# A change to a kernel

A Trainium2 kernel in raw Bass. Each change is traced through the code before it is run; then its result is given, and at the end why.

## The inputs

From the reference program:

~~~python
kernel_name = 'mk_flamingo_gated_d1_seqx_r4_bb9a1c'
~~~

The reference program's inputs, by name, type and shape:

~~~text
x: float32 [4, 1024, 256]
ctx_1024: float32 [4, 154, 256]
mask_BxS2_bk0: bool [4, 154]
g_xattn: float32 [1]
g_ffn: float32 [1]
L0_xattn_rms_scale: float32 [256]
L0_xattn_q_w: float32 [4, 256, 64]
L0_xattn_kv_w: float32 [2, 1, 256, 64]
L0_xattn_out_w: float32 [4, 64, 256]
L0_ffn_W1: float32 [1024, 256]
L0_ffn_b1: float32 [1024]
L0_ffn_W2: float32 [256, 1024]
L0_ffn_b2: float32 [256]
~~~

## The kernel

This version passes the check below. Parts that the changes do not touch are left out, as marked.

~~~python
from contextlib import ExitStack
import numpy as np
import concourse.bass as bass
from concourse import mybir
F32 = mybir.dt.float32
F32R = mybir.dt.float32r
U8 = mybir.dt.uint8
ALU = mybir.AluOpType
ACT = mybir.ActivationFunctionType
AX = mybir.AxisListType
P = 128
LN_EPS = 1e-5
# ... lines 13 to 15 left out
def flamingo_block(nc, x, ctx_main, ctx_tail, mask, gates, rms_scale, wq, wk, wv, wo, w1t, b1, w2t, b2,
                   rope_q_cos, rope_q_sin, rope_k_cos, rope_k_sin, ident, out):
    B, T, D = x.shape
    H = wo.shape[1]
    C = wo.shape[0]
    S = mask.shape[1]
    F = w1t.shape[1]
    KD = D // P
    NT = 4
    GT = NT * P
    NG = B * T // GT
    NF = F // P
    TAIL = S - P
    TP = 32
    HP = H // 2
    CT = B + 1
    assert H * TP == P and B * TP == P and 2 * C == P and NG == 2 * B and KD == 2
    x_g = x.rearrange("b (h t p) d -> (b h) p t d", h=2, t=NT)
    out_g = out.rearrange("b (h t p) d -> (b h) p t d", h=2, t=NT)
    with ExitStack() as ctx:
        def sb(name, shape, dt=F32):
            return ctx.enter_context(nc.sbuf_tensor(name, shape, dt))
        def sem(name):
            return ctx.enter_context(nc.semaphore(name))
        ident_sb = sb("ident_sb", [P, P])
# ... lines 41 to 43 left out
        gate = sb("gate", [P, 2])
# ... lines 45 to 48 left out
        scale_raw = sb("scale_raw", [P, KD])
        scale1 = sb("scale1", [P, KD])
        wq_hi = sb("wq_hi", [P, KD, H * C], F32R)
        wq_lo = sb("wq_lo", [P, KD, H * C], F32R)
        wkv_raw = sb("wkv_raw", [P, KD, 3, C])
        wkv_s = sb("wkv_s", [P, KD, 3, C])
        wo_raw = sb("wo_raw", [P, H, D])
        w_tern = [sb("w1_tern", [P, KD * F], F32R), sb("w2_tern", [P, NF * D], F32R)]
# ... lines 57 to 59 left out
        b1_sb = sb("b1_sb", [P, NF])
        b2_gated = sb("b2_gated", [P, D])
        mask_u8 = sb("mask_u8", [P, B, S], U8)
        mask_bias = sb("mask_bias", [P, B, S])
        mask_now = sb("mask_now", [P, S])
# ... lines 65 to 72 left out
        vw_hi = sb("vw_hi", [P, B, H + 1, D], F32R)
        vw_lo = sb("vw_lo", [P, B, H + 1, D], F32R)
        x_sb = [sb(f"x_sb{p}", [P, NT, D]) for p in range(2)]
        bn1 = sb("bn1", [P, NT, 6])
        mv1 = sb("mv1", [P, NT, 2])
        ve1 = sb("ve1", [P, NT])
        r1 = sb("r1", [P, NT])
        xn = sb("xn", [P, NT, D])
        xnT_hi = sb("xnT_hi", [P, KD, GT], F32R)
        xnT_lo = sb("xnT_lo", [P, KD, GT], F32R)
        q_cos = [sb(f"q_cos{j}", [P, D]) for j in range(2)]
        q_sin = [sb(f"q_sin{j}", [P, D]) for j in range(2)]
        qT_hi = [sb(f"qT_hi{j}", [P, HP, P], F32R) for j in range(2)]
        qT_lo = [sb(f"qT_lo{j}", [P, HP, P], F32R) for j in range(2)]
# ... lines 87 to 90 left out
        pT_hi = [sb(f"pT_hi{j}", [P, H + 1, P], F32R) for j in range(2)]
        pT_lo = [sb(f"pT_lo{j}", [P, H + 1, P], F32R) for j in range(2)]
# ... lines 93 to 96 left out
        x1nT_hi = sb("x1nT_hi", [P, KD, GT], F32R)
        x1nT_lo = sb("x1nT_lo", [P, KD, GT], F32R)
        prob = [sb(f"prob{t}", [P, H, S]) for t in range(NT)]
        prob_tail = sb("prob_tail", [P, NT, H, TP])
        x1_both = sb("x1_both", [P, 2 * NT * D])
        x1 = [x1_both[:, NT * D * p:NT * D * (p + 1)].rearrange("p (t d) -> p t d", t=NT) for p in range(2)]
        x1n = xn
        h_all = sb("h_all", [P, 4 * GT])
        h_act = [h_all[:, GT * j:GT * (j + 1)] for j in range(4)]
        hT_hi = sb("hT_hi", [P, NF, GT], F32R)
        hT_lo = sb("hT_lo", [P, NF, GT], F32R)
# ... lines 108 to 113 left out
        w2_raw = sb("w2_raw", [P, NF * D])
        of_x1, of_w2 = Borrow(x1_both), Borrow(w2_raw)
        of_hi = Borrow(hT_hi[:].rearrange("p c t -> p (c t)"))
        of_lo = Borrow(hT_lo[:].rearrange("p c t -> p (c t)"))
        ctx_flat = of_w2.take(CT * D)
        ctx_sb = ctx_flat.rearrange("p (t d) -> p t d", t=CT)
        ctx_nT = ctx_flat.rearrange("p (k s) -> p k s", k=KD)
        k_rot = of_w2.take(CT * P).rearrange("p (t j c) -> p t j c", t=CT, j=2)
        ctx_n = of_x1.take(CT * D).rearrange("p (t d) -> p t d", t=CT)
        b2_raw = of_x1.take(D)
        k_a, k_b = (s_neg[j][:].rearrange("p h s -> p (h s)")[:, 0:CT * C].rearrange("p (t j c) -> p t j c", t=CT, j=2)
                    for j in range(2))
        wq_s = prob[0][:].rearrange("p h s -> p (h s)")[:, 0:KD * H * C].rearrange("p (k n) -> p k n", k=KD)
        wq_raw = of_x1.take(KD * H * C).rearrange("p (k n) -> p k n", k=KD)
# ... lines 128 to 130 left out
        w_abs = of_lo.take(KD * F)
        wo_hi = of_lo.take(H * D).rearrange("p (h d) -> p h d", h=H)
        wo_lo = of_lo.take(H * D).rearrange("p (h d) -> p h d", h=H)
        w_raw = [h_all, w2_raw]
        w_low = x1_both[:, NT * D:]
        def psum(name):
            return [ctx.enter_context(nc.psum_tensor(f"{name}{j}", [P, 512], F32)) for j in range(2)]
        ps_t, ps_m, ps_s, ps_h = psum("ps_t"), psum("ps_m"), psum("ps_s"), psum("ps_h")
        ctx_in, tab_in, wkv_in, wq_in, wo_in, w_in, gate_in, mask_in, b2_in, ident_in, rope_in = (
            sem(n) for n in ("ctx_in", "tab_in", "wkv_in", "wq_in", "wo_in", "w_in", "gate_in", "mask_in",
                             "b2_in", "ident_in", "rope_in"))
        x_in = [sem("x_in0"), sem("x_in1")]
        out_done = [sem("out_done0"), sem("out_done1")]
        const_set, ctx_zeroed, zeros_set, gate_set = (
            sem(n) for n in ("const_set", "ctx_zeroed", "zeros_set", "gate_set"))
        ctx_bn_done, ctx_stats, ctx_ms_done, ctx_rstd, ctx_normed, ctxT_filled, ctxT_copied = (
            sem(n) for n in ("ctx_bn_done", "ctx_stats", "ctx_ms_done", "ctx_rstd", "ctx_normed",
                             "ctxT_filled", "ctxT_copied"))
        scale1_set, wkv_scaled, wq_scaled, wq_hi_set, wq_set, wo_hi_set, wo_set = (
            sem(n) for n in ("scale1_set", "wkv_scaled", "wq_scaled", "wq_hi_set", "wq_set", "wo_hi_set", "wo_set"))
        k_filled, k_products, k_rotated, kT_filled, kk_hi_set, kk_set = (
            sem(n) for n in ("k_filled", "k_products", "k_rotated", "kT_filled", "kk_hi_set", "kk_set"))
        v_filled, v_hi_set, v_set, v_tail_set, vw_filled, vw_hi_set, vw_set = (
            sem(n) for n in ("v_filled", "v_hi_set", "v_set", "v_tail_set", "vw_filled", "vw_hi_set", "vw_set"))
        w_summed, w_total, w_scaled, w_thr_set, w_low_set, w_set, b2_set, mask_f_set, mask_now_set = (
            sem(n) for n in ("w_summed", "w_total", "w_scaled", "w_thr_set", "w_low_set", "w_set", "b2_set",
                             "mask_f_set", "mask_now_set"))
# ... lines 158 to 191 stand in the diff
            step(1, 1, 0)
            with eng.Fori(1, B - 1, 1) as b:
                step(b * 2, 0, b)
                step(b * 2 + 1, 1, b)
            for i in range(NG - 2, NG + 2):
                step(i, i % 2, i // 2)
        VW = [(b, h) for b in range(B) for h in (0, 2, None)]
        vw_banks = [ps_h[0], ps_h[1], ps_s[0], ps_s[1]]
        def vw_slot(dst, b, h):
            if h is None:
                return dst[:, b, H, :], slice(0, D)
            return dst[:, b, h:h + 2, :].rearrange("p a d -> p (a d)"), slice(0, 2 * D)
        def kk_parts(dst, rows, col):
            main = ps_s[0][rows, :].rearrange("p (b s) -> p b s", b=B)
            tails = ps_s[1][rows, 0:P].rearrange("p (b s) -> p b s", b=B)[:, :, 0:TAIL]
            return [(dst[rows, :, col:col + P], main), (dst[rows, :, col + P:col + S], tails)]
        block = ctx.enter_context(nc.Block())
        @block.sync
        def _(sp):
            sp.dma_start(ctx_sb[:, 0:B, :], ctx_main.rearrange("b p d -> p b d")).then_inc(ctx_in, 16)
            sp.wait_ge(ctx_zeroed, 1)
            for b in range(B):
                sp.dma_start(ctx_sb[TP * b:TP * b + TAIL, B, :], ctx_tail[b]).then_inc(ctx_in, 16)
            sp.dma_start(x_sb[0][:], x_g[0]).then_inc(x_in[0], 16)
            sp.dma_start(rq_cos[:], rope_q_cos).then_inc(rope_in, 16)
            sp.dma_start(rq_sin[:], rope_q_sin).then_inc(rope_in, 16)
            sp.dma_start(x_sb[1][:], x_g[1]).then_inc(x_in[1], 16)
            sp.dma_start(b1_sb[:], b1).then_inc(w_in, 16)
            sp.dma_start(w_raw[0][:].rearrange("p (k f) -> p k f", k=KD),
                         w1t.rearrange("(k p) f -> p k f", p=P)).then_inc(w_in, 16)
            sp.wait_ge(v_filled, 2)
            sp.wait_ge(kT_filled, 2)
            sp.dma_start(w_raw[1][:].rearrange("p (k f) -> p k f", k=NF),
                         w2t.rearrange("(k p) d -> p k d", p=P)).then_inc(w_in, 16)
# ... lines 226 to 232 stand in the diff
                    sp.dma_start(x_sb[p][:], x_g[i + 2]).then_inc(x_in[p], 16)
            loop(sp, step, lambda: None)
            for p in range(2):
                sp.wait_ge(out_done[p], 16 * B)
        @block.gpsimd
        def _(pool):
# ... lines 239 to 253 left out
            def rstd(ve, r, var_sem, rstd_sem, i):
                pool.wait_ge(var_sem, i + 1)
                pool.tensor_tensor(r[:], ve[:], neghalf[:, 0:NT], ALU.pow).then_inc(rstd_sem, 1)
            rstd(ve1, r1, ln1_var, ln1_rstd, 0)
            pool.memset(prob_tail[:], 0.0).then_inc(zeros_set, 1)
# ... lines 259 to 268 left out
            def step(i, p, b):
                att, nxt, f1, _ = has(i)
                def add_b2():
                    if f1:
                        pool.wait_ge(x1n_done, i * NT)
                        if isinstance(i, int) and i == 1:
                            pool.wait_ge(b2_set, 1)
                        b2s = b2_gated[:].rearrange("p (a d) -> p a d", a=1).to_broadcast([P, NT, D])
                        pool.tensor_tensor(x1[1 - p], x1[1 - p], b2s, ALU.add).then_inc(y_base, 1)
                if not att:
# ... lines 279 to 285 stand in the diff
                    pool.wait_ge(inv_done, i * NT + (t + 1))
                    inv = p_inv[:, t, :].rearrange("p (h a) -> p h a", a=1)
                    main, tail = prob[t][:, :, 0:P], prob[t][:, :, P:S]
                    pool.tensor_tensor(main, main, inv.to_broadcast([P, H, P]), ALU.mult)
                    pool.tensor_tensor(prob_tail[:, t, :, 0:TAIL], tail, inv.to_broadcast([P, H, TAIL]),
# ... lines 291 to 305 stand in the diff
        def _(act):
            act.dma_start(ident_sb[:], ident).then_inc(ident_in, 16)
            act.dma_start(scale_raw[:], rms_scale).then_inc(wkv_in, 16)
            act.dma_start(wkv_raw[:, :, 0, :], wk.rearrange("(k p) c -> p k c", p=P)).then_inc(wkv_in, 16)
# ... lines 310 to 317 left out
            nc.scalar.activation(gate[:], gate_raw[:], ACT.Tanh).then_inc(gate_set, 1)
            act.wait_ge(wo_in, 32)
            nc.scalar.activation(wo_hi[:], wo_raw[:], ACT.Copy).then_inc(wo_hi_set, 1)
            for k in range(KD):
                act.wait_ge(ctxT_filled, k + 1)
                nc.scalar.activation(ctx_nT[:, k, 0:B * P], ps_s[k][:], ACT.Copy).then_inc(ctxT_copied, 1)
            act.wait_ge(ctxT_filled, 3)
            nc.scalar.activation(ctx_nT[:, :, B * P:], ps_h[0][:, 0:KD * P].rearrange("p (k s) -> p k s", k=KD),
                                 ACT.Copy).then_inc(ctxT_copied, 1)
            def hi_part(n, dst, src):
# ... lines 328 to 334 stand in the diff
                nc.scalar.activation(v_tmp[C:P, cols], ps[C:P], ACT.Copy).then_inc(v_hi_set, 1)
            act.wait_ge(kT_filled, 2)
            act.wait_ge(zeros_set, 3)
            for half in range(2):
                rows = slice(C * half, C * (half + 1))
                for dst, src in kk_parts(kk_hi, rows, S * half):
                    nc.scalar.activation(dst, src, ACT.Copy).then_inc(kk_hi_set, 1)
            for n, (b, h) in enumerate(VW):
                act.wait_ge(vw_filled, n + 1)
                dst, cols = vw_slot(vw_hi, b, h)
                nc.scalar.activation(dst, vw_banks[n % 4][:, cols], ACT.Copy, scale=gate[:, 0:1]).then_inc(vw_hi_set, 1)
            act.wait_ge(w_in, 16 * 3)
            for m in range(2):
                if m:
                    act.wait_ge(w_summed, m)
                nc.scalar.activation(w_abs[:], w_raw[m][:, :], ACT.Abs, accum_out=w_sums[:, m:m + 1]).then_inc(w_summed, 1)
# ... lines 351 to 357 stand in the diff
                        e = nc.scalar.activation(prob[t][:, h, :], s_neg[t % 2][:, h, :], ACT.Exp,
                                                 bias=s_min[t % 2][:, h:h + 1], scale=-1.0,
                                                 accum_out=p_sum[:, t, h:h + 1])
                    e.then_inc(exp_done, 1)
# ... lines 362 to 411 stand in the diff
            dve.wait_ge(ctx_in, 16 * (B + 1))
            for t in range(CT):
                dve.bn_stats(ctx_bn[:, t, :], ctx_sb[:, t, :]).then_inc(ctx_bn_done, 1)
# ... lines 415 to 418 left out
            def sums1(i, p, b):
                dve.wait_ge(x_in[p], b * 16 + 16)
                for t in range(NT):
                    dve.bn_stats(bn1[:, t, :], x_sb[p][:, t, :]).then_inc(bn1_done, 1)
# ... lines 423 to 428 left out
            def variances1(i):
                variances(i, bn1, mv1, ln1_stats, ve1, ln1_var, 1.0 + RMS_EPS, LN_EPS * RMS_EPS)
            def variances2(i):
                variances(i, bn2, mv2, ln2_stats, ve2, ln2_var, 1.0, LN_EPS)
            def norm1(i, p):
                dve.wait_ge(ln1_rstd, i + 1)
                for t in range(NT):
                    dve.tensor_scalar(xn[:, t, :], x_sb[p][:, t, :], mv1[:, t, 0:1], r1[:, t:t + 1],
                                      ALU.subtract, ALU.mult).then_inc(xn_done, 1)
            def lo_part(n, dst, src, hi):
                dve.wait_ge(t_hi, n + 1)
                dve.tensor_tensor(dst, src, hi, ALU.subtract).then_inc(t_lo, 1)
# ... lines 441 to 443 left out
            for k in range(KD):
# ... lines 445 to 449 left out
            sums1(0, 0, 0)
            dve.wait_ge(bn1_done, NT)
            variances1(0)
            dve.wait_ge(wq_in, 16)
            for k in range(KD):
                dve.tensor_scalar(wq_s[:, k], wq_raw[:, k], scale1[:, k:k + 1], None, ALU.mult).then_inc(wq_scaled, 1)
            dve.wait_ge(wq_scaled, KD)
# ... lines 457 to 459 left out
            norm1(0, 0)
            dve.wait_ge(k_filled, 1)
            dve.wait_ge(tab_in, 32)
            kps = ps_h[1][:, 0:CT * C].rearrange("p (t j c) -> p t j c", t=CT, j=2)
# ... lines 464 to 466 left out
                                  ALU.mult).then_inc(k_products, 1)
            dve.wait_ge(k_products, 4)
            for j in range(2):
# ... lines 470 to 476 stand in the diff
            dve.wait_ge(kk_hi_set, 4)
            for half in range(2):
                rows = slice(C * half, C * (half + 1))
                for (dst, src), (hi, _) in zip(kk_parts(kk_lo, rows, S * half), kk_parts(kk_hi, rows, S * half)):
                    dve.tensor_tensor(dst, src, hi, ALU.subtract).then_inc(kk_set, 1)
            dve.wait_ge(mask_in, 16)
            dve.tensor_scalar(mask_bias[:], mask_u8[:], MASK_FILL, -MASK_FILL, ALU.mult, ALU.add).then_inc(mask_f_set, 1)
            dve.wait_ge(gate_set, 1)
            dve.wait_ge(b2_in, 16)
            dve.tensor_scalar(b2_gated[:], b2_raw, gate[:, 1:2], None, ALU.mult).then_inc(b2_set, 1)
            for n, (b, h) in enumerate(VW):
                dve.wait_ge(vw_hi_set, n + 1)
                hi, cols = vw_slot(vw_hi, b, h)
                dve.scalar_tensor_tensor(vw_slot(vw_lo, b, h)[0], vw_banks[n % 4][:, cols], gate[:, 0:1], hi,
# ... lines 491 to 493 left out
            def ternary():
                dve.wait_ge(w_total, 1)
                dve.tensor_scalar(w_scale[:], ps_h[0][:, 0:2], 1.0 / (D * F), 1e-8, ALU.mult,
# ... lines 497 to 501 left out
                for n in range(4):
                    m, cols = n // 2, slice(n % 2 * NT * D, (n % 2 + 1) * NT * D)
# ... lines 504 to 508 left out
                    dve.scalar_tensor_tensor(w_tern[m][:, cols], w_raw[m][:, cols], w_thr[:, 0, m:m + 1], w_low,
                                             ALU.is_gt, ALU.subtract).then_inc(w_set, 1)
            def step(i, p, b):
# ... lines 512 to 520 stand in the diff
                                      q.rearrange("p (a c) -> p a c", a=2 * H), cos, ALU.mult)
                    sin = rq_sin[:, pos].rearrange("p (a j) c -> p a j c", a=1).to_broadcast([P, H, 2, C // 2])
                    dve.tensor_tensor(q_sin[t % 2][:].rearrange("p (h j c) -> p h j c", h=H, j=2)[:, :, ::-1, :],
# ... lines 524 to 531 stand in the diff
                    dve.tensor_tensor(s[:, 0, :], ps_s[0][:, 0:S], mask_now[:], ALU.add).then_inc(s_first, 1)
                    for h in range(1, H):
                        dve.tensor_tensor_reduce(
                            s[:, h, :], ps_s[h // 2][:, S * (h % 2):S * (h % 2 + 1)], mask_now[:],
                            1.0, 3.4e38, ALU.add, ALU.min, least[:, h:h + 1])
                    dve.wait_ge(s_first, i * NT + (t + 1))
                    dve.tensor_reduce(least[:, 0:1], s[:, 0, :], AX.X, ALU.min).then_inc(s_masked, 1)
                def inverse(t):
                    dve.wait_ge(exp_done, i * NT + (t + 1))
                    dve.reciprocal(p_inv[:, t, :], p_sum[:, t, :]).then_inc(inv_done, 1)
# ... lines 542 to 564 stand in the diff
                def split_h(c):
                    if not f1:
# ... lines 567 to 645 stand in the diff
        def _(pe):
            def products(dst, pairs):
                for n, (lhs, rhs) in enumerate(pairs):
                    m = pe.matmul(dst, lhs, rhs, start=(n == 0), stop=(n == len(pairs) - 1))
                return m
            def transposed_tiles(n, dst, src, k):
                if not (isinstance(n, int) and n < 2):
                    pe.wait_ge(t_lo, n - 1)
                for t in range(NT):
                    m = pe.transpose(dst[:, P * t:P * (t + 1)], src[:, t, P * k:P * (k + 1)], ident_sb[:])
                m.then_inc(t_filled, 1)
            pe.wait_ge(ident_in, 16)
            pe.wait_ge(ctx_normed, CT)
            for k in range(KD):
                for t in range(B):
                    m = pe.transpose(ps_s[k][:, P * t:P * (t + 1)], ctx_n[:, t, P * k:P * (k + 1)], ident_sb[:])
                m.then_inc(ctxT_filled, 1)
            for k in range(KD):
                m = pe.transpose(ps_h[0][:, P * k:P * (k + 1)], ctx_n[:, B, P * k:P * (k + 1)], ident_sb[:])
# ... lines 665 to 671 stand in the diff
                m = products(ps_h[1][:, C * t:C * (t + 1)],
                             [(ctx_nT[:, k, P * t:P * (t + 1)], wkv_s[:, k, 0, :]) for k in range(KD)])
            m.then_inc(k_filled, 1)
            for cols, dst in ((slice(0, B * P), ps_m[0][:]), (slice(B * P, CT * P), ps_m[1][:, 0:P])):
                products(dst, [(wkv_s[:, k, 1:3, :].rearrange("p a c -> p (a c)"), ctx_nT[:, k, cols])
                               for k in range(KD)]).then_inc(v_filled, 1)
            pe.wait_ge(k_rotated, 2)
            for t in range(CT):
                dst = ps_s[0][:, P * t:P * (t + 1)] if t < B else ps_s[1][:, 0:P]
                m = pe.transpose(dst, k_rot[:, t].rearrange("p j c -> p (j c)"), ident_sb[:])
# ... lines 682 to 699 left out
            def sum_weights():
                pe.wait_ge(w_summed, 2)
                pe.wait_ge(const_set, 2)
                pe.matmul(ps_h[0][:, 0:2], ones_sb[:], w_sums[:], start=True, stop=True).then_inc(w_total, 1)
# ... lines 704 to 718 stand in the diff
                                   for a, w in ((xnT_hi, wq_hi), (xnT_hi, wq_lo), (xnT_lo, wq_hi))]
                             ).then_inc(m_filled, 1)
# ... lines 721 to 737 stand in the diff
                        m = products(ps_s[a][:, 0:2 * S],
                                     [(qT_hi[t % 2][:, a, :], kk_hi[:, b, :]), (qT_hi[t % 2][:, a, :], kk_lo[:, b, :]),
                                      (qT_lo[t % 2][:, a, :], kk_hi[:, b, :])])
                    m.then_inc(s_filled, 1)
                def p_T(t):
# ... lines 743 to 759 stand in the diff
                                   for a, w in ((hi, vw_hi), (hi, vw_lo), (lo, vw_hi))]).then_inc(m_filled, 1)
                def x1_T():
# ... lines 762 to 773 stand in the diff
                        pe.wait_ge(h_gelu, i * NF + (c - 1 - NF))
                    w = w_tern[0][:].rearrange("p (k f) -> p k f", k=KD)
                    products(ps_h[c % 2][:], [(w[:, k, P * c:P * (c + 1)], a[:, k, :]) for k in range(KD)
                                              for a in (x1nT_hi, x1nT_lo)]).then_inc(h_filled, 1)
                def ffn_out(t):
                    if not y:
                        return
                    if t == 0:
                        pe.wait_ge(h_split, i * NF - NF)
                    w = w_tern[1][:].rearrange("p (c d) -> p c d", c=NF)
# ... lines 784 to 793 stand in the diff
                q_T(1)
                scores(0)
                q(2)
                ffn_out(2)
# ... lines 798 to 825 stand in the diff
def _rotation(positions, half):
    timescale = np.float32(MAX_WAVELENGTH) ** (np.float32(1.0 / half) * np.arange(half, dtype=np.float32))
    angle = positions.astype(np.float32)[..., None] / timescale.astype(np.float32)
    return np.cos(angle).astype(np.float32), np.sin(angle).astype(np.float32)
def kernel(x, ctx_1024, mask_BxS2_bk0, g_xattn, g_ffn, L0_xattn_rms_scale, L0_xattn_q_w, L0_xattn_kv_w,
# ... lines 831 to 835 left out
    B, T, D = x.shape
    S = memory.shape[1]
    H, _, C = q_w.shape
    p, half = np.arange(P), C // 2
    q_cos, q_sin = _rotation(S + p[:, None] + P * np.arange(T // P)[None, :], half)
# ... lines 841 to 843 left out
    tables = {
        "rope_q_cos": q_cos, "rope_q_sin": np.stack([q_sin, -q_sin], 2),
# ... lines 846 to 848 left out
    arrays = {
# ... lines 850 to 853 left out
        "rms_scale": np.asarray(L0_xattn_rms_scale).reshape(D // P, P).T,
        "wq": q_w.transpose(1, 0, 2).reshape(D, H * C),
# ... lines 856 to 863 left out
    args = {name: nc.dram_tensor(f"in_{name}", a.shape, mybir.dt.from_np(a.dtype), kind="ExternalInput").ap()
            for name, a in arrays.items()}
    out = nc.dram_tensor("out_x", x.shape, F32, kind="ExternalOutput").ap()
# ... lines 867 to 869 left out
~~~

## The check

Each version is built for the chip and then run in the instruction-level simulator with its race detector on. The run must end, and the outputs must be finite and agree with the reference within bounds. A version can fail by a data race, a semaphore race, a deadlock, NaN or inf, wrong values, a read of memory that it has not written, or a refusal by the build. The simulator fills memory that was never written with NaN and refuses most reads of bytes that still belong to an earlier tile.

## Change 1, to the kernel above

~~~diff
--- before.py
+++ after.py
@@ -158,34 +158,39 @@
         t_filled, t_hi, t_lo = sem("t_filled"), sem("t_hi"), sem("t_lo")
         m_filled, m_read = sem("m_filled"), sem("m_read")
         s_filled, s_first, s_masked = sem("s_filled"), sem("s_first"), sem("s_masked")
-        h_filled, h_gelu, h_hi, h_split = sem("h_filled"), sem("h_gelu"), sem("h_hi"), sem("h_split")
+        h_filled, h_gelu, h_split = sem("h_filled"), sem("h_gelu"), sem("h_split")
         bn1_done, ln1_stats, ln1_var, ln1_rstd, xn_done = (
             sem(n) for n in ("bn1_done", "ln1_stats", "ln1_var", "ln1_rstd", "xn_done"))
         bn2_done, ln2_stats, ln2_var, ln2_rstd, x1n_done = (
             sem(n) for n in ("bn2_done", "ln2_stats", "ln2_var", "ln2_rstd", "x1n_done"))
         q_roped, exp_done, inv_done, prob_done, y_base = (
             sem(n) for n in ("q_roped", "exp_done", "inv_done", "prob_done", "y_base"))
-        T_SLOT = {"x1n": 0, "q": 2, "p": 6, "xn": 14}
-        def t_use(i, kind, k=0):
-            if isinstance(i, int) and i == NG:
-                return 16 * i - 2 + k
-            return i * 16 + (T_SLOT[kind] + k)
-        def t_bank(kind, k=0):
-            return ps_t[(T_SLOT[kind] + k) % 2]
-        M_SLOT = {"q": (0, 1, 4, 6), "y": (2, 3, 5, 7), "att": (8, 9, 10, 11)}
-        def m_use(i, kind, t):
-            if isinstance(i, int) and i < 2:
-                return 8 * i + {"q": 0, "att": 4}[kind] + t
-            if isinstance(i, int) and i >= NG:
-                return 12 * NG - 8 + 4 * (i - NG) + t
-            return i * 12 + (M_SLOT[kind][t] - 8)
-        def m_bank(i, kind, t):
-            alone = isinstance(i, int) and (i < 2 or i >= NG)
-            return ps_m[(t if alone else M_SLOT[kind][t]) % 2]
         def has(i):
             if not isinstance(i, int):
                 return True, True, True, True
             return i < NG, i + 1 < NG, 1 <= i <= NG, i >= 2
+        T_ORDER = ("q0", "q1", "q2", "x1n0", "x1n1", "q3", "p0", "tail0", "p1", "tail1", "xn0", "xn1",
+                   "p2", "tail2", "p3", "tail3")
+        M_ORDER = ("q0", "q1", "y0", "y1", "q2", "y2", "q3", "y3", "att0", "att1", "att2", "att3")
+        def present(order, i):
+            att, nxt, f1, y = has(i)
+            stage = {"q": att, "p": att, "tail": att, "att": att, "xn": nxt, "x1n": f1, "y": y}
+            return [u for u in order if stage[u[:-1]]]
+        def use(order, first, i, what):
+            if isinstance(i, int):
+                return first + sum(len(present(order, j)) for j in range(i)) + present(order, i).index(what)
+            ahead = use(order, first, 2, what) - 2 * len(order)
+            return i * len(order) + ahead
+        def t_use(i, what):
+            return use(T_ORDER, KD, i, what)
+        def m_use(i, what):
+            return use(M_ORDER, 0, i, what)
+        def bank(banks, uses, i, what):
+            return banks[uses(i if isinstance(i, int) else 2, what) % 2]
+        def t_bank(i, what):
+            return bank(ps_t, t_use, i, what)
+        def m_bank(i, what):
+            return bank(ps_m, m_use, i, what)
         def loop(eng, step, between):
             step(0, 0, 0)
             between()
@@ -226,7 +231,7 @@
             def step(i, p, b):
                 att, _, _, y = has(i)
                 if y:
-                    sp.wait_ge(m_read, m_use(i, "y", NT - 1) + 1)
+                    sp.wait_ge(m_read, m_use(i, f"y{NT - 1}") + 1)
                     sp.dma_start(out_g[i - 2], x1[p][:]).then_inc(out_done[p], 16)
                 if att and not (isinstance(i, int) and i + 2 >= NG):
                     sp.wait_ge(bn2_done, i * NT + NT)
@@ -279,7 +284,7 @@
                     add_b2()
                     return
                 def rope_add(t):
-                    pool.wait_ge(m_read, m_use(i, "q", t) + 1)
+                    pool.wait_ge(m_read, m_use(i, f"q{t}") + 1)
                     q = q_cos[t % 2]
                     pool.tensor_tensor(q[:], q[:], q_sin[t % 2][:], ALU.add).then_inc(q_roped, 1)
                 def normalise(t):
@@ -291,15 +296,15 @@
                                        ALU.mult).then_inc(prob_done, 1)
                 rope_add(0)
                 rope_add(1)
+                if nxt:
+                    rstd(ve1, r1, ln1_var, ln1_rstd, i + 1)
                 rope_add(2)
                 normalise(0)
                 rope_add(3)
-                add_b2()
                 normalise(1)
                 normalise(2)
-                if nxt:
-                    rstd(ve1, r1, ln1_var, ln1_rstd, i + 1)
                 normalise(3)
+                add_b2()
                 rstd(ve2, r2, ln2_var, ln2_rstd, i)
             loop(pool, step, lambda: None)
         @block.scalar
@@ -328,7 +333,7 @@
                 act.wait_ge(t_filled, n + 1)
                 nc.scalar.activation(dst, src, ACT.Copy).then_inc(t_hi, 1)
             for k in range(KD):
-                hi_part(k, xnT_hi[:, k, :], t_bank("xn", k)[:])
+                hi_part(k, xnT_hi[:, k, :], ps_t[k][:])
             for n, (cols, ps) in enumerate(((slice(0, B * P), ps_m[0][:]), (slice(B * P, CT * P), ps_m[1][:, 0:P]))):
                 act.wait_ge(v_filled, n + 1)
                 nc.scalar.activation(v_T[0:C, cols], ps[0:C], ACT.Copy).then_inc(v_hi_set, 1)
@@ -351,7 +356,7 @@
             def step(i, p, b):
                 att, nxt, f1, _ = has(i)
                 def q_hi(t):
-                    hi_part(t_use(i, "q", t), qT_hi[t % 2][:].rearrange("p a b -> p (a b)"), t_bank("q", t)[:, 0:D])
+                    hi_part(t_use(i, f"q{t}"), qT_hi[t % 2][:].rearrange("p a b -> p (a b)"), t_bank(i, f"q{t}")[:, 0:D])
                 def exps(t):
                     act.wait_ge(s_masked, i * NT + (t + 1))
                     for h in range(H):
@@ -362,50 +367,55 @@
                 def p_hi(t):
                     if t < 2:
                         if not (isinstance(i, int) and i == 0):
-                            act.wait_ge(m_filled, m_use(i - 1, "att", t + 2) + 1)
+                            act.wait_ge(m_filled, m_use(i - 1, f"att{t + 2}") + 1)
                     else:
-                        act.wait_ge(m_filled, m_use(i, "att", t - 2) + 1)
-                    hi_part(t_use(i, "p", 2 * t), pT_hi[t % 2][:, 0:H, :].rearrange("p h s -> p (h s)"),
-                            t_bank("p", 2 * t)[:])
-                    hi_part(t_use(i, "p", 2 * t + 1), pT_hi[t % 2][:, H, :], t_bank("p", 2 * t + 1)[:, 0:P])
+                        act.wait_ge(m_filled, m_use(i, f"att{t - 2}") + 1)
+                    hi_part(t_use(i, f"p{t}"), pT_hi[t % 2][:, 0:H, :].rearrange("p h s -> p (h s)"),
+                            t_bank(i, f"p{t}")[:])
+                    hi_part(t_use(i, f"tail{t}"), pT_hi[t % 2][:, H, :], t_bank(i, f"tail{t}")[:, 0:P])
                 def gelu(c):
                     if not f1:
                         return
                     act.wait_ge(h_filled, i * NF + (c + 1 - NF))
                     if not (isinstance(i, int) and i == 1 and c < 4):
                         act.wait_ge(h_split, i * NF + (c - 3 - NF))
-                    nc.scalar.activation(h_act[c % 4][:], ps_h[c % 2][:], ACT.Gelu,
-                                         bias=b1_sb[:, c:c + 1]).then_inc(h_gelu, 1)
-                if f1:
-                    for k in range(KD):
-                        hi_part(t_use(i, "x1n", k), x1nT_hi[:, k, :], t_bank("x1n", k)[:])
+                    for dst in (h_act[c % 4][:], hT_hi[:, c, :]):
+                        g = nc.scalar.activation(dst, ps_h[c % 2][:], ACT.Gelu, bias=b1_sb[:, c:c + 1])
+                    g.then_inc(h_gelu, 1)
+                def x1n_hi():
+                    if f1:
+                        for k in range(KD):
+                            hi_part(t_use(i, f"x1n{k}"), x1nT_hi[:, k, :], t_bank(i, f"x1n{k}")[:])
+                def xn_hi():
+                    if nxt:
+                        for k in range(KD):
+                            hi_part(t_use(i, f"xn{k}"), xnT_hi[:, k, :], t_bank(i, f"xn{k}")[:])
                 if att:
                     q_hi(0)
                     q_hi(1)
                     exps(0)
                     q_hi(2)
                     exps(1)
+                x1n_hi()
+                if att:
+                    exps(2)
                     q_hi(3)
-                    exps(2)
                     p_hi(0)
-                    exps(3)
                 gelu(0)
                 if att:
+                    exps(3)
                     p_hi(1)
+                xn_hi()
                 gelu(1)
+                gelu(2)
                 if att:
                     p_hi(2)
-                gelu(2)
+                gelu(3)
+                gelu(4)
                 if att:
                     p_hi(3)
-                gelu(3)
-                gelu(4)
-                gelu(5)
-                if nxt:
-                    for k in range(KD):
-                        hi_part(t_use(i, "xn", k), xnT_hi[:, k, :], t_bank("xn", k)[:])
-                gelu(6)
-                gelu(7)
+                for c in range(5, NF):
+                    gelu(c)
             loop(act, step, lambda: None)
         @block.vector
         def _(dve):
@@ -470,7 +480,7 @@
                 dve.tensor_tensor(k_rot[:, :, j, :], k_a[:].rearrange("p t j c -> p t (j c)"),
                                   k_b[:].rearrange("p t j c -> p t (j c)"), ALU.add).then_inc(k_rotated, 1)
             for k in range(KD):
-                lo_part(k, xnT_lo[:, k, :], t_bank("xn", k)[:], xnT_hi[:, k, :])
+                lo_part(k, xnT_lo[:, k, :], ps_t[k][:], xnT_hi[:, k, :])
             for n, (cols, ps) in enumerate(((slice(0, B * P), ps_m[0][:]), (slice(B * P, CT * P), ps_m[1][:, 0:P]))):
                 dve.wait_ge(v_hi_set, 2 * n + 2)
                 dve.tensor_tensor(v_T[C:P, cols], ps[C:P], v_tmp[C:P, cols], ALU.subtract).then_inc(v_set, 1)
@@ -512,9 +522,9 @@
                 att, nxt, f1, y = has(i)
                 first = isinstance(i, int) and i == 0
                 def rope(t):
-                    n = m_use(i, "q", t)
+                    n = m_use(i, f"q{t}")
                     dve.wait_ge(m_filled, n + 1)
-                    q = m_bank(i, "q", t)[:, 0:D]
+                    q = m_bank(i, f"q{t}")[:, 0:D]
                     pos = NT * p + t
                     cos = rq_cos[:, pos, :].rearrange("p (a c) -> p a c", a=1).to_broadcast([P, 2 * H, C // 2])
                     dve.tensor_tensor(q_cos[t % 2][:].rearrange("p (a c) -> p a c", a=2 * H),
@@ -524,8 +534,8 @@
                                       q.rearrange("p (h j c) -> p h j c", h=H, j=2), sin,
                                       ALU.mult).then_inc(m_read, 1)
                 def q_lo(t):
-                    lo_part(t_use(i, "q", t), qT_lo[t % 2][:].rearrange("p a b -> p (a b)"),
-                            t_bank("q", t)[:, 0:D], qT_hi[t % 2][:].rearrange("p a b -> p (a b)"))
+                    lo_part(t_use(i, f"q{t}"), qT_lo[t % 2][:].rearrange("p a b -> p (a b)"),
+                            t_bank(i, f"q{t}")[:, 0:D], qT_hi[t % 2][:].rearrange("p a b -> p (a b)"))
                 def mask_and_min(t):
                     dve.wait_ge(s_filled, i * NT + (t + 1))
                     s, least = s_neg[t % 2], s_min[t % 2]
@@ -542,23 +552,23 @@
                 def ffn_out(t):
                     if not y:
                         return
-                    n = m_use(i, "y", t)
+                    n = m_use(i, f"y{t}")
                     dve.wait_ge(m_filled, n + 1)
                     dve.wait_ge(y_base, i - 1)
                     ys = x1[p][:, t, :]
-                    dve.scalar_tensor_tensor(ys, m_bank(i, "y", t)[:, 0:D], gate[:, 1:2], ys,
+                    dve.scalar_tensor_tensor(ys, m_bank(i, f"y{t}")[:, 0:D], gate[:, 1:2], ys,
                                              ALU.mult, ALU.add).then_inc(m_read, 1)
                 def p_lo(t):
-                    lo_part(t_use(i, "p", 2 * t), pT_lo[t % 2][:, 0:H, :].rearrange("p h s -> p (h s)"),
-                            t_bank("p", 2 * t)[:], pT_hi[t % 2][:, 0:H, :].rearrange("p h s -> p (h s)"))
-                    lo_part(t_use(i, "p", 2 * t + 1), pT_lo[t % 2][:, H, :], t_bank("p", 2 * t + 1)[:, 0:P],
+                    lo_part(t_use(i, f"p{t}"), pT_lo[t % 2][:, 0:H, :].rearrange("p h s -> p (h s)"),
+                            t_bank(i, f"p{t}")[:], pT_hi[t % 2][:, 0:H, :].rearrange("p h s -> p (h s)"))
+                    lo_part(t_use(i, f"tail{t}"), pT_lo[t % 2][:, H, :], t_bank(i, f"tail{t}")[:, 0:P],
                             pT_hi[t % 2][:, H, :])
                 def residual(t):
-                    n = m_use(i, "att", t)
+                    n = m_use(i, f"att{t}")
                     dve.wait_ge(m_filled, n + 1)
                     if t == 0 and not (isinstance(i, int) and i < 2):
                         dve.wait_ge(out_done[p], b * 16)
-                    dve.tensor_tensor(x1[p][:, t, :], m_bank(i, "att", t)[:, 0:D], x_sb[p][:, t, :],
+                    dve.tensor_tensor(x1[p][:, t, :], m_bank(i, f"att{t}")[:, 0:D], x_sb[p][:, t, :],
                                       ALU.add).then_inc(m_read, 1)
                     dve.wait_ge(m_read, n + 1)
                     dve.bn_stats(bn2[:, t, :], x1[p][:, t, :]).then_inc(bn2_done, 1)
@@ -567,79 +577,79 @@
                         return
                     g = i * NF + (c + 1 - NF)
                     dve.wait_ge(h_gelu, g)
-                    dve.tensor_copy(hT_hi[:, c, :], h_act[c % 4][:]).then_inc(h_hi, 1)
-                    dve.wait_ge(h_hi, g)
                     dve.tensor_tensor(hT_lo[:, c, :], h_act[c % 4][:], hT_hi[:, c, :], ALU.subtract).then_inc(h_split, 1)
-                if att:
-                    if p == 0:
-                        dve.tensor_copy(mask_now[:], mask_bias[:, b, :]).then_inc(mask_now_set, 1)
-                    rope(0)
-                    rope(1)
-                if f1:
-                    for k in range(KD):
-                        lo_part(t_use(i, "x1n", k), x1nT_lo[:, k, :], t_bank("x1n", k)[:], x1nT_hi[:, k, :])
-                ffn_out(0)
-                if att:
-                    q_lo(0)
-                    if p == 0:
-                        dve.wait_ge(mask_now_set, b + 1)
-                ffn_out(1)
-                if att:
-                    q_lo(1)
-                    mask_and_min(0)
-                    rope(2)
-                ffn_out(2)
-                if att:
-                    q_lo(2)
-                    mask_and_min(1)
-                    inverse(0)
-                    rope(3)
-                ffn_out(3)
-                if att:
-                    q_lo(3)
-                    mask_and_min(2)
-                    inverse(1)
-                    mask_and_min(3)
-                    inverse(2)
-                if nxt:
-                    sums1(i + 1, 1 - p, b if p == 0 else b + 1)
-                    dve.wait_ge(bn1_done, i * NT + 2 * NT)
-                if att:
-                    p_lo(0)
+                def x1n_lo():
+                    if f1:
+                        for k in range(KD):
+                            lo_part(t_use(i, f"x1n{k}"), x1nT_lo[:, k, :], t_bank(i, f"x1n{k}")[:], x1nT_hi[:, k, :])
+                def xn_lo():
                     if nxt:
-                        variances1(i + 1)
-                    inverse(3)
-                split_h(0)
-                if att:
-                    residual(0)
-                    p_lo(1)
-                if nxt:
-                    norm1(i + 1, 1 - p)
-                split_h(1)
-                if att:
-                    residual(1)
-                    p_lo(2)
-                split_h(2)
-                if att:
-                    residual(2)
-                    p_lo(3)
-                split_h(3)
-                split_h(4)
-                if att:
-                    residual(3)
-                    dve.wait_ge(bn2_done, i * NT + NT)
-                split_h(5)
-                if att:
-                    variances2(i)
-                if nxt:
-                    for k in range(KD):
-                        lo_part(t_use(i, "xn", k), xnT_lo[:, k, :], t_bank("xn", k)[:], xnT_hi[:, k, :])
-                split_h(6)
-                if att:
+                        for k in range(KD):
+                            lo_part(t_use(i, f"xn{k}"), xnT_lo[:, k, :], t_bank(i, f"xn{k}")[:], xnT_hi[:, k, :])
+                def norm2():
                     dve.wait_ge(ln2_rstd, i + 1)
                     for t in range(NT):
                         dve.tensor_scalar(x1n[:, t, :], x1[p][:, t, :], mv2[:, t, 0:1], r2[:, t:t + 1],
                                           ALU.subtract, ALU.mult).then_inc(x1n_done, 1)
+                if not att:
+                    x1n_lo()
+                    for t in range(NT):
+                        ffn_out(t)
+                    for c in range(NF):
+                        split_h(c)
+                    return
+                if p == 0:
+                    dve.tensor_copy(mask_now[:], mask_bias[:, b, :]).then_inc(mask_now_set, 1)
+                rope(0)
+                rope(1)
+                if nxt:
+                    sums1(i + 1, 1 - p, b if p == 0 else b + 1)
+                ffn_out(0)
+                if nxt:
+                    dve.wait_ge(bn1_done, i * NT + 2 * NT)
+                q_lo(0)
+                if nxt:
+                    variances1(i + 1)
+                ffn_out(1)
+                q_lo(1)
+                if p == 0:
+                    dve.wait_ge(mask_now_set, b + 1)
+                mask_and_min(0)
+                rope(2)
+                ffn_out(2)
+                q_lo(2)
+                mask_and_min(1)
+                inverse(0)
+                rope(3)
+                x1n_lo()
+                mask_and_min(2)
+                inverse(1)
+                ffn_out(3)
+                q_lo(3)
+                if nxt:
+                    norm1(i + 1, 1 - p)
+                p_lo(0)
+                mask_and_min(3)
+                inverse(2)
+                residual(0)
+                inverse(3)
+                p_lo(1)
+                xn_lo()
+                residual(1)
+                split_h(0)
+                split_h(1)
+                p_lo(2)
+                split_h(2)
+                residual(2)
+                split_h(3)
+                p_lo(3)
+                split_h(4)
+                residual(3)
+                dve.wait_ge(bn2_done, i * NT + NT)
+                split_h(5)
+                variances2(i)
+                split_h(6)
+                norm2()
                 split_h(7)
             loop(dve, step, ternary)
         @block.tensor
@@ -665,7 +675,7 @@
             m.then_inc(ctxT_filled, 1)
             pe.wait_ge(xn_done, NT)
             for k in range(KD):
-                transposed_tiles(k, t_bank("xn", k), xn, k)
+                transposed_tiles(k, ps_t[k], xn, k)
             pe.wait_ge(wkv_scaled, KD)
             pe.wait_ge(ctxT_copied, 3)
             for t in range(CT):
@@ -704,15 +714,16 @@
             def step(i, p, b):
                 att, nxt, f1, y = has(i)
                 def bank_m(kind, t):
-                    n = m_use(i, kind, t)
+                    n = m_use(i, f"{kind}{t}")
                     if not (isinstance(n, int) and n < 2):
                         pe.wait_ge(m_read, n - 1)
-                    return m_bank(i, kind, t)[:, 0:D]
+                    return m_bank(i, f"{kind}{t}")[:, 0:D]
                 def q(t):
                     if not att:
                         return
                     if t == 0:
-                        pe.wait_ge(t_lo, xn_ready)
+                        ready = KD if isinstance(i, int) and i == 0 else t_use(i - 1, "xn1") + 1
+                        pe.wait_ge(t_lo, ready)
                     tile = slice(P * t, P * (t + 1))
                     dst = bank_m("q", t)
                     products(dst, [(a[:, k, tile], w[:, k, :]) for k in range(KD)
@@ -721,17 +732,17 @@
                 def q_T(t):
                     if not att:
                         return
-                    n = t_use(i, "q", t)
+                    n = t_use(i, f"q{t}")
                     pe.wait_ge(t_lo, n - 1)
                     pe.wait_ge(q_roped, i * NT + (t + 1))
                     for a in range(HP):
-                        m = pe.transpose(t_bank("q", t)[:, P * a:P * (a + 1)], q_cos[t % 2][:, P * a:P * (a + 1)],
+                        m = pe.transpose(t_bank(i, f"q{t}")[:, P * a:P * (a + 1)], q_cos[t % 2][:, P * a:P * (a + 1)],
                                          ident_sb[:])
                     m.then_inc(t_filled, 1)
                 def scores(t):
                     if not att:
                         return
-                    pe.wait_ge(t_lo, t_use(i, "q", t) + 1)
+                    pe.wait_ge(t_lo, t_use(i, f"q{t}") + 1)
                     if not (isinstance(i, int) and i == 0 and t == 0):
                         pe.wait_ge(s_masked, i * NT + t)
                     for a in range(HP):
@@ -743,17 +754,17 @@
                     if not att:
                         return
                     pe.wait_ge(prob_done, i * NT + (t + 1))
-                    n = t_use(i, "p", 2 * t)
+                    n = t_use(i, f"p{t}")
                     pe.wait_ge(t_lo, n - 1)
                     for h in range(H):
-                        m = pe.transpose(t_bank("p", 2 * t)[:, P * h:P * (h + 1)], prob[t][:, h, 0:P], ident_sb[:])
+                        m = pe.transpose(t_bank(i, f"p{t}")[:, P * h:P * (h + 1)], prob[t][:, h, 0:P], ident_sb[:])
                     m.then_inc(t_filled, 1)
                     pe.wait_ge(t_lo, n)
-                    pe.transpose(t_bank("p", 2 * t + 1)[:, 0:P], prob_tail[:, t].rearrange("p h s -> p (h s)"), ident_sb[:]).then_inc(t_filled, 1)
+                    pe.transpose(t_bank(i, f"tail{t}")[:, 0:P], prob_tail[:, t].rearrange("p h s -> p (h s)"), ident_sb[:]).then_inc(t_filled, 1)
                 def attend(t):
                     if not att:
                         return
-                    pe.wait_ge(t_lo, t_use(i, "p", 2 * t + 1) + 1)
+                    pe.wait_ge(t_lo, t_use(i, f"tail{t}") + 1)
                     dst = bank_m("att", t)
                     hi, lo = pT_hi[t % 2], pT_lo[t % 2]
                     products(dst, [(a[:, c, :], w[:, b, c, :]) for c in range(H + 1)
@@ -762,12 +773,12 @@
                     if f1:
                         pe.wait_ge(x1n_done, i * NT)
                         for k in range(KD):
-                            transposed_tiles(t_use(i, "x1n", k), t_bank("x1n", k), x1n, k)
+                            transposed_tiles(t_use(i, f"x1n{k}"), t_bank(i, f"x1n{k}"), x1n, k)
                 def ffn_in(c):
                     if not f1:
                         return
                     if c == 0:
-                        pe.wait_ge(t_lo, t_use(i, "x1n", 1) + 1)
+                        pe.wait_ge(t_lo, t_use(i, "x1n1") + 1)
                         if isinstance(i, int) and i == 1:
                             pe.wait_ge(w_set, 4)
                     if not (isinstance(i, int) and i == 1 and c < 2):
@@ -784,10 +795,13 @@
                     dst = bank_m("y", t)
                     products(dst, [(a[:, c, P * t:P * (t + 1)], w[:, c, :]) for c in range(NF)
                                    for a in (hT_hi, hT_lo)]).then_inc(m_filled, 1)
-                xn_ready = 2 if isinstance(i, int) and i == 0 else i * 16
+                def xn_T():
+                    if nxt:
+                        pe.wait_ge(xn_done, i * NT + 2 * NT)
+                        for k in range(KD):
+                            transposed_tiles(t_use(i, f"xn{k}"), t_bank(i, f"xn{k}"), xn, k)
                 q(0)
                 q(1)
-                x1_T()
                 ffn_out(0)
                 q_T(0)
                 ffn_out(1)
@@ -798,28 +812,26 @@
                 q_T(2)
                 scores(1)
                 q(3)
+                x1_T()
+                scores(2)
                 ffn_out(3)
                 q_T(3)
-                scores(2)
-                scores(3)
                 p_T(0)
                 ffn_in(0)
+                scores(3)
+                ffn_in(1)
                 attend(0)
                 p_T(1)
-                ffn_in(1)
+                xn_T()
                 attend(1)
+                ffn_in(2)
                 p_T(2)
-                ffn_in(2)
+                ffn_in(3)
                 attend(2)
+                ffn_in(4)
                 p_T(3)
-                ffn_in(3)
-                ffn_in(4)
+                ffn_in(5)
                 attend(3)
-                ffn_in(5)
-                if nxt:
-                    pe.wait_ge(xn_done, i * NT + 2 * NT)
-                    for k in range(KD):
-                        transposed_tiles(t_use(i, "xn", k), t_bank("xn", k), xn, k)
                 ffn_in(6)
                 ffn_in(7)
             loop(pe, step, sum_weights)
~~~

### Trace

1. Hunks in order.
- Semaphore `h_hi` is dropped; `T_SLOT`/`M_SLOT` give way to `T_ORDER`, `M_ORDER`, `present`, `use`; banks `ps_t`, `ps_m` are chosen by use number mod 2.
- Sync: the name of the `m_read` wait for `y3`.
- Pool: the `ln1` `rstd` moves up, `add_b2` moves below `normalise(3)` (`r1`, `x1`, `y_base`).
- Scalar: setup uses `ps_t[k]`; `gelu` writes both `h_act[c % 4]` and `hT_hi[:, c, :]`; `x1n_hi`, `xn_hi`, `exps` and `p_hi` are reordered.
- Vector: `split_h` loses its copy; `sums1`, `variances1`, `norm1`, `x1n_lo`, `xn_lo` move; a separate `if not att:` path appears.
- Tensor: new names; `x1_T` moves from before `ffn_out(0)` to after `q(3)`; `xn_T` moves up; `scores(3)`, `ffn_in` are interleaved.

2. Numbering. M per step: step 0 has 8 uses, step 1 has 8 (`y` is `i >= 2`), so `use(M_ORDER, 0, 2, "q0")` is 16 and `ahead` is 16 - 24 = -8; symbolic `i` gives 12i - 8 + index. T: KD = 2 first, step 0 has 14 (no `x1n`), step 1 has 16, so step 2 starts at 32 and symbolic gives 16i + index. For `i` = 2, `m_use(i - 1, "att2")` is 12 - 8 + 10 = 14; the integer form gives 8 + 6 = 14. Both per-step counts are even, so the bank parity used for symbolic steps is right. The numbering agrees.

3. Does each engine follow T_ORDER in a full step? Tensor: `q_T(0)`, `q_T(1)`, `q_T(2)`, `x1_T`, `q_T(3)`, `p_T(0)`, `p_T(1)`, `xn_T`, `p_T(2)`, `p_T(3)`. Scalar: `q_hi` 0 to 2, `x1n_hi`, `q_hi(3)`, `p_hi(0)`, `p_hi(1)`, `xn_hi`, `p_hi(2)`, `p_hi(3)`. Vector has the same sequence of `lo_part`. M_ORDER: tensor gives q0 q1 y0 y1 q2 y2 q3 y3 att0..3; vector reads rope 0, 1, ffn 0, 1, rope 2, ffn 2, rope 3, ffn 3, residuals. Both match.

4. Can `gelu` overwrite `hT_hi` while `ffn_out` still reads the earlier group? `act.wait_ge(h_filled, ...)` needs `ffn_in(c)`, issued after `ffn_out(3)`. The Trainium skill's TensorE page says matmuls complete in program order, so those reads are over. The vector reads of the earlier step are covered from c = 3 by `h_split`, and for smaller c by the earlier `x1n_lo`/norm chain, which needs later vector work. The increment sits on the second ACTIVATE; that page calls the scalar queue strict FIFO, and `h_act` is written first. At `i == 1`, `of_hi`'s borrowers stand partly in left-out lines; `ffn_in(0)` waits on `w_set` 4, after the printed setup work.

5. `x1n = xn` shares one buffer. Can `norm1` overwrite it before `x1_T` has read it? `x1n_lo()` precedes `norm1` on vector and waits `t_hi`, which follows `t_filled` of those transposes. `norm2` comes after `xn_lo()`, which closes the other direction.

6. Middle step, tested for a cycle. Vector reaches `x1n_lo` after `rope(3)`; before it `ffn_out(0..2)` have incremented `m_read`. Tensor's `q(3)` has index 6 and waits for uses through index 4 (`q2`), read by `rope(2)`. `x1_T` then waits `x1n_done` of the previous step, and `t_lo` through `q2`. Scalar's `x1n_hi` follows `exps(1)`, which needs `mask_and_min(1)`, already before `x1n_lo`. `q_T(3)` needs `rope_add(3)`, behind `normalise(0)`, whose `inverse(0)` precedes `rope(3)`. `scores(3)` follows `ffn_in(0)`, whose waits are met by `x1n_lo` and last step's gelu. `gelu(4)` needs `split_h(0)`, issued before `p_lo(2)`. Middle steps advance.

7. Last groups. `for i in range(NG - 2, NG + 2)` runs `i` = NG. There `has(NG)` gives att False, nxt False, f1 True, y True. Suspicion: does the separate vector path still agree with tensor's new order? M uses are y0..y3, starting at F = 16 + 12(NG - 2) = 12NG - 8, which is also the total of `m_read` increments once step NG - 1 is finished.

Tensor at NG, with the attention helpers returning at once: `ffn_out(0)`, `ffn_out(1)`, `ffn_out(2)`, `x1_T`, `ffn_out(3)`, then `ffn_in`. The printed context has `q(2)` then `ffn_out(2)`, and only after `q_T(2)`, `scores(1)`, `q(3)` comes the added `x1_T()`.

Each `ffn_out` goes through `bank_m`: `pe.wait_ge(m_read, n - 1)`.
- y0: n = F, waits F - 1; met.
- y1: n = F + 1, waits F; met.
- y2: n = F + 2, waits F + 1; needs one read belonging to step NG.

Vector at NG runs `if not att:` and begins with `x1n_lo()`, before `for t in range(NT): ffn_out(t)`. Its `lo_part` does `dve.wait_ge(t_hi, n + 1)` with n = `t_use(NG, "x1n0")` = 16NG - 2.

Who raises `t_hi` that far? Scalar's `x1n_hi()`, through `act.wait_ge(t_filled, n + 1)`. `t_filled` comes from `transposed_tiles` in `x1_T`, which stands behind y2 in tensor's stream.

The only increments of `m_read` are vector's `rope`, `ffn_out` and `residual`. None is left before `x1n_lo`, since step NG - 1's are all within F.

8. The circle is: tensor in `ffn_out(2)` waits for vector's `ffn_out(0)`; vector waits in `x1n_lo` for scalar; scalar waits for `x1_T`; that follows `ffn_out(2)` on tensor. Could the PE pull `x1_T` ahead? The TensorE page says only LDWEIGHTS is pulled ahead, while matmuls stay in program order, and a transpose is a matmul there. The removed order had `x1_T()` before `ffn_out(0)`, and so before y2, which is the order that a leading `x1n_lo` needs.

9. Remaining places. `add_b2` gives `y_base` i in step i, and `ffn_out` of step i + 1 waits for i; it works on `x1[1 - p]`, untouched by vector in that step. The early `rstd` waits `ln1_var`, raised after `q_lo(0)`, which depends only on `rope_add(0)` ahead of it. `sums1` moved up waits `x_in`, whose DMA is issued in the previous step. `s_neg` reuse in `mask_and_min(3)` follows `inverse(1)`. No race is seen in these.

10. Weighing: the wait circle in step NG is met on every schedule, and nothing earlier in the printed lines breaks. The forecast is that steps 0 to NG - 1 run and the kernel then stops in step NG with tensor, scalar and vector waiting on one another: a deadlock.

Verdict before the run: it deadlocks (chance of passing: 3 in 100).

### Result

The version deadlocked.

~~~text
DeadlockException: Deadlock detected!
simulate(): machine quiescent with 41 timeline(s) still parked — deadlock:
  core 0 I-1097: parked on SemWait { wait: SyncWait { sync_type: semaphore, id: 155, ant_name: Some("t_filled"), wait_mode: sem_ge_imm, wait_value: Some(127), wait_reg: None }, receive_overhead_ns: 8 }
  core 0 I-131: parked on SemWait { wait: SyncWait { sync_type: semaphore, id: 159, ant_name: Some("m_read"), wait_mode: sem_ge_imm, wait_value: Some(92), wait_reg: None }, receive_overhead_ns: 0 }
  core 0 I-2324: parked on SemWait { wait: SyncWait { sync_type: semaphore, id: 156, ant_name: Some("t_hi"), wait_mode: sem_ge_imm, wait_value: Some(127), wait_reg: None }, receive_overhead_ns: 7 }
  core 0 I-4403: parked on SemWait { wait: SyncWait { sync_type: semaphore, id: 159, ant_name: Some("m_read"), wait_mode: sem_ge_imm, wait_value: Some(89), wait_reg: None }, receive_overhead_ns: 29 }
[cut]
~~~

## Trying a fix

Steps 7 and 8 found it. At NG = 8, tensor's y2 waits `m_read` 89, vector's `x1n_lo` waits `t_hi` 127, scalar waits `t_filled` 127, and sync's store waits `m_read` 92; the rest is cut. Vector's short path must read y0 before `x1n_lo()`.

~~~diff
--- before.py
+++ after.py
@@ -593,7 +593,7 @@
                                           ALU.subtract, ALU.mult).then_inc(x1n_done, 1)
                 if not att:
-                    x1n_lo()
                     for t in range(NT):
                         ffn_out(t)
+                    x1n_lo()
                     for c in range(NF):
                         split_h(c)
~~~

Reads of y0 and y1 now release tensor's y2 and y3. The transposes between them wait for `t_lo` at most 126, already reached in step 7, so vector can finish y3 before `x1n_lo`, and `ffn_in(0)` then gets its 128. Step NG + 1 has no `x1n_lo`. Counts and banks stay the same. The remaining risk is a race that the deadlock hid, perhaps from the direct writes to `hT_hi` or lines left out. Chance of passing: 90 in 100.

The patched version passed the check.

The run confirms that `ffn_out(0)` ahead of `x1n_lo()` breaks the wait circle; no chip ran it. The patch cures the fault, but it puts `x1n_lo()` behind all four reads when tensor's y3 needs those of y0 and y1 alone. In step NG `ffn_in(0)` now also waits for vector's read of y3. Placing `x1n_lo()` just before `ffn_out(3)` would follow tensor's order.

## Why change 1 failed

The rule comes from `bank_m`: with two banks, use n waits for the read of use n - 2, so vector must reach that read without first waiting, directly or through another engine, for use n or for anything that tensor issues after it. Before the change, tensor ran `x1_T()` ahead of `ffn_out(0)`, which protected a leading `x1n` stage on vector. A chip would hang too (not run): the Trainium skill's "Debugging Trainium Hangs" names unsatisfiable semaphore waits as a cause of hangs.

The trace in hindsight. The forecast of a deadlock was right, and steps 7 and 8 decided it.

Step 4 is false in "covered from c = 3 by `h_split`, and for smaller c by the earlier `x1n_lo`/norm chain". `gelu(0)` waits for `h_split` 8(i-1) - 3 = 8(i-2) + 5, which already includes the earlier read of column 0; c = 1 and 2 are covered likewise. At `i` = 1, where the wait is skipped for c < 4, there is no earlier group. Its conclusion stands. Step 4 also touched left-out lines about the borrowers of `of_hi`.

The patched version leaves the buffer moves of steps 4, 5 and 9 untouched and passes with the race detector on, so in the simulator those doubts are settled.

To carry over. When a stage is moved within one engine's order, compare the other engines' order with the new one in every kind of step, the drain iteration's special path included, with the absent stages struck out; in none may a waiting engine put its wait for the moved stage ahead of the reads that let the moving engine reach that stage. This rests on the code's waits and on TensorE's in-order matmuls.
